# A change to a kernel

A Trainium2 kernel in Tile. Each change is traced through the code before it is run; then its result is given, and at the end why.

## The inputs

The reference program's inputs, by name, type and shape:

~~~text
x: float32 [16, 1024, 128]
adj: float32 [16, 1024, 1024]
nodemask: int32 [16, 1024]
L0_gnn_Wv: float32 [128, 128]
L0_gnn_bv: float32 [128]
L0_gnn_Wk: float32 [128, 128]
L0_gnn_bk: float32 [128]
L0_gnn_Wq: float32 [128, 128]
L0_gnn_bq: float32 [128]
L0_gnn_Wo: float32 [128, 128]
L0_gnn_bo: float32 [128]
L1_gnn_Wr1: float32 [128, 128]
L1_gnn_Wx1: float32 [128, 128]
L1_gnn_b1: float32 [128]
L1_gnn_g1: float32 [128]
L1_gnn_be1: float32 [128]
L1_gnn_Wr2: float32 [128, 128]
L1_gnn_Wx2: float32 [128, 128]
L1_gnn_b2: float32 [128]
L1_gnn_g2: float32 [128]
L1_gnn_be2: float32 [128]
L1_gnn_Wr3: float32 [128, 128]
L1_gnn_Wx3: float32 [128, 128]
L1_gnn_b3: float32 [128]
L1_gnn_g3: float32 [128]
L1_gnn_be3: float32 [128]
L1_gnn_Wl: float32 [384, 128]
L1_gnn_bl: float32 [128]
~~~

## The kernel

This version passes the check below. Parts that the changes do not touch are left out, as marked.

~~~python
from contextlib import ExitStack
import concourse.bass as bass
import concourse.tile as tile
from concourse import mybir
from concourse._compat import with_exitstack
F32 = mybir.dt.float32
BF = mybir.dt.bfloat16
H16 = mybir.dt.float16
I32 = mybir.dt.int32
AF = mybir.ActivationFunctionType
OP = mybir.AluOpType
AX = mybir.AxisListType
P = 128
B, N, D = 16, 1024, 128
NB = N // P
# ... lines 16 to 18 left out
PSUM = bass.MemoryType.PSUM
T = 10
C1 = 256
S = P + C1
ITER = 7
AB = 2
ST = 3
ONE_K = 2.0 ** 40
ZERO_K = 2.0 ** 126
ROUND = 2.0 ** 23
BIG = 4096.0
XW = D + 1
def _advance(gen, n=1):
    for _ in range(n):
        if next(gen, gen) is gen:
            return False
    return True
class Dilation:
    def __init__(self, ctx, tc, adj, accT, ones):
# ... lines 38 to 44 stand in the diff
        def const(name, shape, dtype=F32):
            return own.tile(shape, dtype, name=name, bufs=1)
        jp = const("d_jp", [P, P], I32)
        nc.gpsimd.iota(jp, pattern=[[1, P]], base=0, channel_multiplier=-1)
        self.identf, self.identb, self.identh = (const(f"d_id{i}", [P, P], t) for i, t in enumerate((F32, BF, H16)))
        for t in (self.identf, self.identb, self.identh):
            nc.vector.tensor_scalar(t, jp, 0.0, None, op0=OP.is_equal)
        self.up = const("d_up", [P, P], BF)
        nc.vector.tensor_scalar(self.up, jp, 0.0, None, op0=OP.is_gt)
        self.after = const("d_after", [P, P], BF)
        nc.vector.tensor_scalar(self.after, jp, 0.0, None, op0=OP.is_lt)
        nc.vector.scalar_tensor_tensor(self.after, self.identb, BIG, self.after, op0=OP.mult, op1=OP.add)
        self.onesb = const("d_ones", [P, P], BF)
        nc.vector.memset(self.onesb, 1.0)
        self.onesf = const("d_onesf", [P, P])
# ... lines 60 to 64 left out
        ii = const("d_ii", [P, S], I32)
        nc.gpsimd.iota(ii, pattern=[[1, S]], base=1, channel_multiplier=0)
        self.iota = const("d_iota", [P, S], H16)
        nc.vector.tensor_copy(self.iota, ii)
        mi = const("d_mi", [P, NB], I32)
        nc.gpsimd.iota(mi, pattern=[[P, NB]], base=0, channel_multiplier=1)
# ... lines 71 to 90 left out
        self.slot = const("slot", [P, B, NB], I32)
        self.A = {}
    def load(self, b):
        nc = self.nc
        ab = self.pool.tile([P, NB, N], BF, name="ab", bufs=AB)
        diag = bass.AP(tensor=ab.tensor, offset=ab.offset, ap=[list(ab.ap[0]), [N + P, NB], [1, P]])
        self.A[b] = ab, diag
        for k in range(NB):
            st = self.pool.tile([P, N], F32, name="st", bufs=ST)
            nc.sync.dma_start(st, self.adj[b, k * P:(k + 1) * P, :])
            nc.scalar.activation(ab[:, k, :], st, AF.Exp, bias=self.one_k, scale=ONE_K,
                                 accum_out=self.deg[:, b, k:k + 1])
            junk = self.pool.tile([P, N], BF, name="junk", bufs=1)
            nc.scalar.activation(junk, st, AF.Exp, scale=-ZERO_K, accum_out=self.zeros[:, b, k:k + 1])
            yield
        yield
    def mirror(self, b):
        nc = self.nc
        ab, diag = self.A[b]
        for k in range(NB):
            pt = self.psum.tile([P, NB, P], BF, name="pd")
# ... lines 112 to 120 stand in the diff
        nc.vector.scalar_tensor_tensor(junk, diag, 1.0, self.identb[:, None, :].to_broadcast([P, NB, P]),
                                       op0=OP.mult, op1=OP.mult, accum_out=self.loops[:, b:b + 1])
# ... lines 123 to 129 stand in the diff
        upper = self.pool.tile([P, NB, P], BF, name="du", bufs=1)
        nc.vector.tensor_tensor(upper, diag, self.up[:, None, :].to_broadcast([P, NB, P]), op=OP.mult)
        nc.vector.tensor_scalar(first[:, :, 0], deg, T + 0.5, None, op0=OP.is_lt)
        yield
        pf = self.psum.tile([P, NB, 2], F32, name="pd")
        for k in range(NB):
            for j in range(k):
                nc.tensor.matmul(pf[:, k, :], ab[:, j, k * P:(k + 1) * P], away[:, j, :], start=(j == 0), stop=False)
            nc.tensor.matmul(pf[:, k, :], upper[:, k, :], first[:, k, :], start=(k == 0), stop=True)
            nc.vector.scalar_tensor_tensor(away[:, k, 0:1], pf[:, k, 0:1], T + 0.5, deg[:, k:k + 1],
                                           op0=OP.add, op1=OP.is_gt)
            yield
        later = self.later[:, b % 2]
        nc.vector.scalar_tensor_tensor(later, pf[:, :, 1], -1.0, deg, op0=OP.mult, op1=OP.add)
        yield
    def sort(self, b0):
        nc = self.nc
        small = lambda name, shape, dtype=F32: self.pool.tile(shape, dtype, name=name)
        both = slice(b0, b0 + 2)
        away, later = self.away[b0 // 2 % 2], self.later
        kind = small("kind", [P, 2, 2, NB], BF)
        nc.vector.tensor_scalar(kind[:, :, 0, :], away[:, :, :, 0], -1.0, 1.0, op0=OP.mult, op1=OP.add)
        nc.vector.scalar_tensor_tensor(kind[:, :, 1, :], later, 1.5, away[:, :, :, 0], op0=OP.is_lt, op1=OP.mult)
        count = small("count", [P, 2, 2], BF)
        with nc.allow_low_precision("counts of up to 8"):
            nc.vector.tensor_reduce(count, kind, axis=AX.X, op=OP.add)
        pp = self.psum.tile([P, 5, 2, 2, NB], F32, name="pd")
        nc.tensor.matmul(pp[:, 0], self.up, kind, start=True, stop=False)
        for s in range(1, NB):
            nc.tensor.matmul(pp[:, 0, :, :, s:], self.onesb, kind[:, :, :, :NB - s], start=False, stop=(s == NB - 1))
        nc.tensor.matmul(pp[:, 1, :, :, 0], self.onesb, count, start=True, stop=True)
        yield
        size = self.sizes[:, both, :]
        nc.vector.tensor_copy(size, pp[:, 1, :, :, 0])
        rank = small("rank", [P, 2, 2, NB])
        nc.vector.tensor_copy(rank, pp[:, 0])
        core, second = (size[:, :, i:i + 1].to_broadcast([P, 2, NB]) for i in range(2))
        pos = small("pos", [P, 2, NB])
        tmp = small("tmp", [P, 2, NB])
        nc.vector.tensor_sub(pos, self.node[:, None, :].to_broadcast([P, 2, NB]), rank[:, :, 0, :])
        nc.vector.tensor_sub(pos, pos, rank[:, :, 1, :])
        nc.vector.tensor_add(pos, pos, core)
        nc.vector.scalar_tensor_tensor(tmp, pos, P - 0.5, second, op0=OP.is_gt, op1=OP.mult)
        nc.vector.tensor_add(pos, pos, tmp)
        yield
        base = small("base", [P, 2])
        nc.vector.tensor_scalar(base, size[:, :, 0], float(P), None, op0=OP.max)
        nc.vector.tensor_add(rank[:, :, 1, :], rank[:, :, 1, :], base[:, :, None].to_broadcast([P, 2, NB]))
        for i in range(2):
            nc.vector.tensor_sub(tmp, rank[:, :, i, :], pos)
            nc.vector.tensor_mul(tmp, tmp, kind[:, :, i, :])
            nc.vector.tensor_add(pos, pos, tmp)
        nc.vector.tensor_copy(self.slot[:, both, :], pos)
# ... lines 183 to 200 stand in the diff
        nc.vector.tensor_copy(used, pi[:, 1:2])
        rows = self.pool.tile([P, N], F32, name="st", bufs=ST)
        nc.gpsimd.indirect_dma_start(out=rows, out_offset=None, in_=self.adj.rearrange("b n m -> (b n) m"),
                                     in_offset=bass.IndirectOffsetOnAxis(ap=row[:, 0:1], axis=0))
        yield
        left = self.pool.tile([P, N], H16, name="left", bufs=1)
        nc.vector.tensor_tensor_scan(left[:, ::-1], rows[:, ::-1], rows[:, ::-1], 0.0, op0=OP.add, op1=OP.bypass)
        codes = self.pool.tile([P, N], H16, name="codes", bufs=1)
        nc.vector.scalar_tensor_tensor(codes, rows, 1023.0, left, op0=OP.mult, op1=OP.add)
        yield
        pt = self.psum.tile([P, NB, P], H16, name="pd")
        for k in range(NB):
            nc.tensor.transpose(pt[:, k, :], codes[:, k * P:(k + 1) * P], self.identh)
        turned = self.pool.tile([P, NB, P], H16, name="turned", bufs=1)
        nc.scalar.activation(turned, pt, AF.Copy)
        yield
        pq = self.psum.tile([P, S], F32, name="pd")
        for k in range(NB):
            nc.tensor.matmul(pq, turned[:, k, :], onehot[:, k, :], start=(k == 0), stop=(k == NB - 1))
        yield
        dg = self.pool.tile([P, P], BF, name="dg")
        nc.vector.scalar_tensor_tensor(dg, pq[:, :P], used, self.identf, op0=OP.mult, op1=OP.mult,
                                       accum_out=self.dcode[:, b:b + 1])
        nc.vector.tensor_scalar(self.own[:, b, :], dg, 512.0, None, op0=OP.is_gt)
        nc.vector.scalar_tensor_tensor(self.code[:, b, :P], pq[:, :P], used, self.up, op0=OP.mult, op1=OP.mult)
        nc.scalar.activation(self.code[:, b, P:], pq[:, P:], AF.Copy, scale=used)
        yield
    def solve(self, b0, b1):
        nc = self.nc
        G = b1 - b0
        small = lambda name, bufs=1: self.pool.tile([P, B], F32, name=name, bufs=bufs)[:, :G]
        base, even, big, skip, mid, theta, hit, half = (small(f"s{i}") for i in range(8))
        nc.vector.tensor_scalar(base, self.dcode[:, b0:b1], 0.5, -511.75, op0=OP.mult, op1=OP.add)
# ... lines 234 to 243 left out
        def live(b, cols, width):
            g = b - b0
# ... lines 246 to 248 left out
            nc.vector.tensor_scalar(m2, self.code[:, b, cols], 1.0, hit[:, g:g + 1], op0=OP.add, op1=OP.is_equal)
            nc.vector.tensor_sub(m1, m1, m2)
            return m1
        for it in range(ITER):
            thresholds(y)
            py = self.psum.tile([P, B], F32, name="pd")
            for b in range(b0, b1):
                m = live(b, slice(0, P), P)
                nc.tensor.matmul(py[:, b - b0:b - b0 + 1], m, self.half, start=True, stop=True)
# ... lines 258 to 263 left out
        nc.vector.tensor_tensor(self.moved[:, b0:b1], last, y, op=OP.not_equal)
# ... lines 265 to 268 left out
        nc.vector.tensor_scalar(u, self.dcode[:, b0:b1], -1023.0, None, op0=OP.add)
        nc.vector.tensor_scalar(um1, self.dcode[:, b0:b1], -1024.0, None, op0=OP.add)
        slots = self.pool.tile([P, 2], F32, name="slots", bufs=1)
# ... lines 272 to 274 left out
        for b in range(b0, b1):
            g = b - b0
            m = live(b, slice(0, S), S)
            po = self.psum.tile([P, 2 + 2 * P], F32, name="pd")
            for s in range(2):
                nc.tensor.matmul(po[:, s:s + 1], m[:, P + s * P:P + (s + 1) * P], self.half, start=True, stop=True)
            pl = po[:, 2:2 + P]
# ... lines 282 to 286 left out
            nc.vector.scalar_tensor_tensor(self.ones[:, b, :], po[:, :2], 0.25, valid, op0=OP.is_lt, op1=OP.mult)
            low, l2 = (self.pool.tile([P, P], BF, name=f"low{i}") for i in range(2))
            nc.vector.tensor_scalar(low, pl, um1[:, g:g + 1], thl[:, g:g + 1], op0=OP.add, op1=OP.is_gt)
            nc.vector.tensor_scalar(l2, pl, u[:, g:g + 1], htl[:, g:g + 1], op0=OP.add, op1=OP.is_equal)
            nc.vector.tensor_sub(low, low, l2)
            pa = po[:, 2 + P:]
# ... lines 293 to 300 left out
            nc.vector.reciprocal(rd[:, 1:2], rd[:, 0:1])
            nc.vector.tensor_scalar(acc, acc, rd[:, 1:2], None, op0=OP.mult)
            pt = self.psum.tile([P, P], F32, name="pd")
            nc.tensor.transpose(pt, acc, self.identf)
            nc.scalar.activation(self.accT[:, b, :], pt, AF.Copy)
            yield
    def verdict(self, nodemask, keep, recips):
# ... lines 308 to 317 left out
        nc.vector.tensor_reduce(good[:, 0:1], v, axis=AX.X, op=OP.min)
        w = wide()
        nc.vector.tensor_scalar(w, flat(self.odd), 0.5, None, op0=OP.is_lt)
        nc.vector.tensor_reduce(good[:, 1:2], w, axis=AX.X, op=OP.min)
        for i, (src, limit, op) in enumerate(((self.loops, NB - 0.5, OP.is_gt), (self.sizes[:, :, 0], P + 0.5, OP.is_lt),
# ... lines 323 to 325 left out
            nc.vector.tensor_reduce(good[:, 2 + i:3 + i], w[:, :B], axis=AX.X, op=OP.min)
        nm = self.pool.tile([P, P], I32, name="nm", bufs=1)
        nc.sync.dma_start(nm, nodemask.rearrange("b (k i) -> (b k) i", i=P))
        w = wide()
        nc.vector.tensor_scalar(w, nm, 0.0, None, op0=OP.not_equal)
        nc.vector.tensor_scalar(v, nm, 1.0, None, op0=OP.is_equal)
        nc.vector.tensor_mul(w, w, v)
        nc.vector.tensor_reduce(good[:, 6:7], w, axis=AX.X, op=OP.min)
        w = wide()
        nc.vector.tensor_scalar(w, flat(recips), 1e-37, None, op0=OP.is_gt)
        nc.vector.tensor_scalar(v, flat(recips), 2.0, None, op0=OP.is_lt)
        nc.vector.tensor_mul(w, w, v)
        nc.vector.tensor_reduce(good[:, 7:8], w, axis=AX.X, op=OP.min)
        nc.vector.tensor_reduce(good[:, 8:9], good[:, 0:8], axis=AX.X, op=OP.min)
        bad = self.pool.tile([P, 1], BF, name="bad", bufs=1)
        nc.vector.tensor_scalar(bad, good[:, 8:9], -1.0, 1.0, op0=OP.mult, op1=OP.add)
        pb = self.psum.tile([P, 1], F32, name="pd")
        nc.tensor.matmul(pb, self.onesb, bad, start=True, stop=True)
        flag = keep.tile([P, 1], I32, name="flag")
# ... lines 345 to 347 left out
def gnn_kernel(ctx: ExitStack, tc: tile.TileContext, a, out):
    nc = tc.nc
    with tc.tile_pool(name="verdict", bufs=1) as vp:
# ... lines 351 to 356 left out
def fast(ctx: ExitStack, tc: tile.TileContext, a, out, vp):
# ... lines 358 to 360 left out
    consts = ctx.enter_context(tc.tile_pool(name="consts", bufs=1))
# ... lines 362 to 364 left out
    jp = consts.tile([P, P], I32, name="jp")
    nc.gpsimd.iota(jp, pattern=[[1, P]], base=0, channel_multiplier=-1)
    identf = consts.tile([P, P], F32, name="identf")
    nc.vector.tensor_scalar(identf, jp, 0.0, None, op0=OP.is_equal)
# ... lines 369 to 409 left out
    with tc.tile_pool(name="three", bufs=2) as three:
# ... lines 411 to 414 left out
    def layernorm_T(xt, hn, hT, small, psum, tag, rstd):
        st = small.tile([P, NB, nc.vector.BN_STATS_DIM], F32, name="ln_st")
        mv = small.tile([P, NB, 2], F32, name="ln_mv")
        for k in range(NB):
            nc.vector.bn_stats(st[:, k, :], xt[:, k, :D])
# ... lines 420 to 424 left out
        for k in range(NB):
            nc.vector.tensor_scalar(hn[:, k, :], xt[:, k, :D], mv[:, k, 0:1], rs[:, k:k + 1],
# ... lines 427 to 429 left out
        for g in range(2):
            pt = psum.tile([P, 4, P], F32, name=tag)
            for k in range(4):
                nc.tensor.transpose(pt[:, k, :], hn[:, 4 * g + k, :], identf)
            yield
            nc.scalar.activation(hT[:, 512 * g:512 * g + 512], pt.rearrange("p a b -> p (a b)"), AF.Relu)
        yield
    def rstd_sqrt(var, small):
# ... lines 438 to 440 left out
        nc.vector.reciprocal(rs, sd)
        return rs
    def rstd_newton(var, small):
# ... lines 444 to 447 left out
        nt.tensor_scalar(y.bitcast(I32), ve.bitcast(I32), -0.5, float(0x5F3759DF), op0=OP.mult, op1=OP.add)
        for _ in range(3):
# ... lines 450 to 454 left out
    with ExitStack() as s1:
        dil = Dilation(s1, tc, adj, accT, kept)
        att = s1.enter_context(tc.tile_pool(name="att", bufs=2))
        aps = s1.enter_context(tc.tile_pool(name="aps", bufs=2, space=PSUM))
        recips = consts.tile([P, B, NB], F32, name="recips")
        X, Q, K, V = {}, {}, {}, {}
        def load_x(b):
            X[b] = att.tile([P, NB, XW], F32, name="xt", bufs=5)
            nc.sync.dma_start(X[b][:, :, :D], x_in[b].rearrange("(k p) d -> p k d", p=P))
            nc.vector.tensor_copy(X[b][:, :, D], dil.node)
        def project(b):
            xt = X[b]
            hn = att.tile([P, NB, D], F32, name="hn", bufs=1)
            hT = att.tile([P, N], F32, name="hT", bufs=1)
            yield from layernorm_T(xt, hn, hT, att, aps, "pm", rstd_newton)
            Q[b] = att.tile([P, N], F32, name="qT")
            K[b] = att.tile([P, N], F32, name="kT")
            vT = att.tile([P, N], F32, name="hn", bufs=1)
            V[b] = att.tile([P, NB, D + 1], F32, name="vw")
            nc.vector.memset(V[b][:, :, D], 1.0)
            for w, bias, o in ((wq, bq, Q[b]), (wk, bk, K[b]), (wv, bv, vT)):
                for g in range(2):
                    pp = aps.tile([P, 512], F32, name="pm")
                    nc.tensor.matmul(pp, w, hT[:, 512 * g:512 * g + 512], start=True, stop=True)
                    yield
                    nc.scalar.activation(o[:, 512 * g:512 * g + 512], pp, AF.Relu, bias=bias)
            for g in range(2):
                pp = aps.tile([P, 4, P], F32, name="pm")
                for k in range(4):
                    j = 4 * g + k
                    nc.tensor.matmul(pp[:, k, :], vT[:, j * P:(j + 1) * P], wo, start=True, stop=True)
                yield
                nc.vector.tensor_add(V[b][:, 4 * g:4 * g + 4, :D], pp, bo[:, None, :].to_broadcast([P, 4, P]))
            yield
        def scores(b, g, k):
            p = aps.tile([P, 512], F32, name="ps")
            c = slice(512 * g, 512 * g + 512)
            nc.tensor.matmul(p, K[b][:, k * P:(k + 1) * P], Q[b][:, c], start=True, stop=True)
            e = att.tile([P, 512], F32, name="e", bufs=16)
# ... lines 494 to 539 stand in the diff
            next(g)
            AB_[b] = dil.A[b][0]
            yield
            yield from g
        def drain(*gens):
            gens = list(gens)
            while gens:
                gens = [g for g in gens if _advance(g)]
        load_x(0)
# ... lines 549 to 569 stand in the diff
        work = s2.enter_context(tc.tile_pool(name="work", bufs=2))
        ps = s2.enter_context(tc.tile_pool(name="ps", bufs=2, space=PSUM))
        bufs = [big.tile([P, B, N], F32, name=f"h{i}") for i in range(2)]
        stats = big.tile([P, B * 2, nc.vector.BN_STATS_DIM], F32, name="stats")
        nodes = big.tile([P, B, NB], I32, name="nodes")
        def load_x2(b):
            xt = work.tile([P, NB, XW], F32, name="xt")
            nc.sync.dma_start(xt, x2_d[b].rearrange("(k p) d -> p k d", p=P))
            return xt
        def mix(k, b, hT):
            ph = ps.tile([P, 3, P], F32, name="ph")
            for s in range(3):
                nc.tensor.matmul(ph[:, s, :], hT[:, s * P:(s + 1) * P], wr[k], start=True, stop=True)
            hr = work.tile([P, 3, P], F32, name="hr")
            nc.scalar.activation(hr[:, 0, :], ph[:, 0, :], AF.Copy)
            for s in range(2):
                nc.scalar.activation(hr[:, s + 1, :], ph[:, s + 1, :], AF.Copy, scale=kept[:, b, s:s + 1])
            po = ps.tile([P, NB, P], F32, name="po")
            for g in range(2):
                nc.tensor.matmul(po[:, 4 * g:4 * g + 4, :].rearrange("p a b -> p (a b)"), ones3, bs[k],
                                 start=True, stop=False)
            for i in range(NB - 1, -1, -1):
                nc.tensor.matmul(po[:, i, :], hT[:, i * P:(i + 1) * P], wx[k], start=False, stop=(i == 4))
            nc.tensor.matmul(po[:, 0, :], accT[:, b, :], hr[:, 0, :], start=False, stop=False)
            for s in (1, 2):
                nc.tensor.matmul(po[:, s, :], identf, hr[:, s, :], start=False, stop=(s == 2))
            return po
        def normed(po):
            sq = work.tile([P, NB, P], F32, name="sq", bufs=1)
            for g in range(2):
                nc.scalar.activation(sq[:, 4 * g:4 * g + 4, :], po[:, 4 * g:4 * g + 4, :], AF.Square)
            n = work.tile([P, 4, NB], F32, name="nrm")
            nc.vector.tensor_reduce(n[:, 0], sq, axis=AX.X, op=OP.add)
            nc.vector.tensor_scalar(n[:, 1], n[:, 0], NORM_EPS2, None, op0=OP.max)
            nc.scalar.activation(n[:, 2], n[:, 1], AF.Sqrt)
            nc.vector.reciprocal(n[:, 3], n[:, 2])
            ob = work.tile([P, NB, P], F32, name="ob")
            for g in range(2):
                c = slice(4 * g, 4 * g + 4)
                nc.vector.tensor_mul(ob[:, c, :], po[:, c, :], n[:, 3, c, None].to_broadcast([P, 4, P]))
            return ob
        def turn(b, ob, dst):
            for g in range(2):
                pt = ps.tile([P, 4, P], F32, name="pt")
                for k in range(4):
                    nc.tensor.transpose(pt[:, k, :], ob[:, 4 * g + k, :], identf)
                d = dst[:, b, 512 * g:512 * g + 512]
                nc.scalar.activation(d, pt.rearrange("p a b -> p (a b)"), AF.Relu)
                nc.vector.bn_stats(stats[:, 2 * b + g, :], d)
        def batchnorm(k):
# ... lines 620 to 622 left out
            nc.vector.reciprocal(m[:, 3:4], m[:, 2:3])
# ... lines 624 to 631 left out
        def enter(b):
            xt = XT.pop(b)
            nc.vector.tensor_copy(nodes[:, b, :], xt[:, :, D])
            hn = work.tile([P, NB, D], F32, name="hn", bufs=1)
            hT = work.tile([P, N], F32, name="hT")
            for _ in layernorm_T(xt, hn, hT, work, ps, "pt", rstd_sqrt):
# ... lines 638 to 641 left out
        prev = None
        hT = enter(0)
        for b in range(B):
            po = mix(0, b, hT)
            if b + 1 < B:
                hT = enter(b + 1)
            if prev:
                turn(*prev)
            prev = (b, normed(po), bufs[0])
        turn(*prev)
        for k in (1, 2):
# ... lines 653 to 657 left out
            prev = None
            for b in range(B):
                hT = H.pop(b)
                po = mix(k, b, hT)
                if k == 2:
                    xt = XT.pop(b)
                    first = bufs[0][:, b, :]
                    PZ = []
                    for g in range(2):
# ... lines 667 to 672 left out
                        PZ.append(pz)
                if prev:
                    turn(*prev)
                if k == 2:
                    rows = first.rearrange("p (a b) -> p a b", a=NB)
                    for g in range(2):
                        nc.vector.tensor_add(rows[:, 4 * g:4 * g + 4, :], PZ[g], xt[:, 4 * g:4 * g + 4, :D])
# ... lines 680 to 683 left out
                prev = (b, normed(po), bufs[1])
            turn(*prev)
# ... lines 686 to 689 left out
        for b in range(B):
            hT = H.pop(b)
# ... lines 692 to 709 left out
def general(ctx: ExitStack, tc: tile.TileContext, a, out):
# ... lines 711 to 713 left out
    consts = ctx.enter_context(tc.tile_pool(name="consts", bufs=1))
    dram = ctx.enter_context(tc.tile_pool(name="dram", bufs=1, space=bass.MemoryType.DRAM))
    x2_d = [dram.tile([P, NB, D], F32, name=f"x2_d{b}") for b in range(B)]
    keep_d = [dram.tile([NB, B, P, P], BF, name=f"keep_d{s}") for s in range(NB)]
    adjT_d = [[dram.tile([P, NB, 512], F32, name=f"adjT_d{b}_{h}") for h in range(2)] for b in range(B)]
    jp = consts.tile([P, P], I32, name="jp")
    nc.gpsimd.iota(jp, pattern=[[1, P]], base=0, channel_multiplier=-1)
    identf = consts.tile([P, P], F32, name="identf")
    nc.vector.tensor_scalar(identf, jp, 0.0, None, op0=OP.is_equal)
    identb = consts.tile([P, P], BF, name="identb")
    nc.vector.tensor_scalar(identb, jp, 0.0, None, op0=OP.is_equal)
# ... lines 725 to 749 left out
    def layernorm_T(xt, hn, hT, small, psum, tag):
# ... lines 751 to 761 left out
        nc.vector.reciprocal(rs, sd)
# ... lines 763 to 767 left out
        for g in range(2):
            pt = psum.tile([P, 4, P], F32, name=tag)
            for k in range(4):
                nc.tensor.transpose(pt[:, k, :], hn[:, 4 * g + k, :], identf)
            yield
            nc.scalar.activation(hT[:, 512 * g:512 * g + 512], pt.rearrange("p a b -> p (a b)"), AF.Relu)
        yield
    with ExitStack() as s1:
        dil = s1.enter_context(tc.tile_pool(name="dil", bufs=1))
        dsm = s1.enter_context(tc.tile_pool(name="dsm", bufs=2))
        att = s1.enter_context(tc.tile_pool(name="att", bufs=2))
        dps = s1.enter_context(tc.tile_pool(name="dps", bufs=1, space=bass.MemoryType.PSUM))
        aps = s1.enter_context(tc.tile_pool(name="aps", bufs=2, space=bass.MemoryType.PSUM))
        zero = dil.tile([P, P], BF, name="zero")
        nc.vector.memset(zero, 0.0)
        same = dil.tile([P, B], F32, name="same")
        nc.vector.tensor_reduce(same, identf.rearrange("p (s b) -> p b s", b=B), axis=AX.X, op=OP.add)
        num_w = dil.tile([P, P], BF, name="num_w")
        nc.vector.tensor_scalar(num_w.rearrange("p (s b) -> p s b", b=B),
                                same[:, None, :].to_broadcast([P, NB, B]), U, None, op0=OP.mult)
        off_w = dil.tile([P, P], BF, name="off_w")
        nc.vector.scalar_tensor_tensor(off_w, jp, 0.0, num_w, op0=OP.is_gt, op1=OP.mult)
        seg = dil.tile([P, NB], F32, name="seg")
        nc.vector.tensor_reduce(seg, identf.rearrange("p (s b) -> p s b", b=B), axis=AX.X, op=OP.add)
        thr = dil.tile([P, NB], F32, name="thr")
        nc.vector.tensor_scalar(thr, seg, -1.5, 2.0, op0=OP.mult, op1=OP.add)
        qn = dil.tile([P, N], F32, name="qn")
        nmi = att.tile([P, N], I32, name="nmi", tag="hn", bufs=1)
        for s in range(NB):
            nc.sync.dma_start(nmi[16 * s:16 * s + 16, :], nodemask)
        nc.vector.tensor_scalar(qn, nmi, 0.0, 2048.0 * U2, op0=OP.is_equal, op1=OP.mult)
        nc.vector.tensor_scalar(qn, qn, HALF_Q * U2, None, op0=OP.add)
        nmr = att.tile([P, P], I32, name="nmr", tag="oT")
        nc.sync.dma_start(nmr, nodemask.rearrange("b (k i) -> (b k) i", i=P))
        nmf = att.tile([P, P], F32, name="nmf", tag="o")
        nc.vector.tensor_copy(nmf, nmr)
        pt = aps.tile([P, P], F32, name="pm")
        nc.tensor.transpose(pt, nmf, identf)
        nc.vector.tensor_copy(mfc, pt)
        W = {}
        def load_rows(I, c):
            if c == 0:
                W[I] = dil.tile([P, P, P], BF, name="W", bufs=2)
            stg = dil.tile([P, 8, P], F32, name="stg", bufs=3)
# ... lines 812 to 816 left out
        def load_keep(J, c):
            KC[c] = dil.tile([P, 16, P], BF, name="kc", bufs=3)
            src = keep_d[J].rearrange("I b j m -> (I b) j m")
            nc.sync.dma_start(KC[c][:16 * J], src[:16 * J, 16 * c:16 * c + 16, :])
        def step(I, r):
# ... lines 822 to 839 left out
            nc.vector.tensor_scalar(e, cm, first, None, op0=OP.is_equal)
# ... lines 841 to 846 left out
        def flip(I, g):
            if g == 0:
                KT[I] = dil.tile([P, P, P], BF, name="kt")
            pt = dps.tile([P, 8, P], BF, name="pt")
            for k in range(8):
                nc.tensor.transpose(pt[:, k, :], W[I][:, 8 * g + k, :], identb)
            nc.scalar.activation(KT[I][:, :, 8 * g:8 * g + 8], pt.rearrange("j m p -> j p m"), AF.Identity,
                                 scale=-1.0, bias=1.0)
        def store_keep(I):
            for s in list(range(I + 1, NB)) + list(range(I + 1)):
# ... lines 857 to 879 left out
        def load_adj(t):
            ad = att.tile([P, N], F32, name="adj", bufs=3)
            nc.sync.dma_start(ad, adj[t // NB, (t % NB) * P:(t % NB + 1) * P, :])
            return ad
        def load_x(b):
            xt = att.tile([P, NB, D], F32, name="xt")
            nc.sync.dma_start(xt, x_in[b].rearrange("(k p) d -> p k d", p=P))
            return xt
        def attention():
            NT = B * NB
            AD = {t: load_adj(t) for t in range(2)}
            XT = {0: load_x(0)}
            NM = {}
            def mask_bias(t):
                NM[t] = att.tile([P, N], F32, name="nb")
                nc.gpsimd.tensor_scalar(NM[t], AD[t], 1.0, NEG, op0=OP.subtract, op1=OP.mult)
            mask_bias(0)
            for b in range(B):
                xt = XT.pop(b)
                if b + 1 < B:
                    XT[b + 1] = load_x(b + 1)
                hn = att.tile([P, NB, D], F32, name="hn", bufs=1)
                hT = att.tile([P, N], F32, name="hT", bufs=1)
                yield from layernorm_T(xt, hn, hT, att, aps, "pm")
                qT = att.tile([P, N], F32, name="qT", bufs=1)
                kT = att.tile([P, N], F32, name="kT", bufs=1)
                v = att.tile([P, NB, D], F32, name="v", bufs=1)
                for w, bias, o in ((wq, bq, qT), (wk, bk, kT)):
                    for g in range(2):
                        pp = aps.tile([P, 512], F32, name="pm")
                        nc.tensor.matmul(pp, w, hT[:, 512 * g:512 * g + 512], start=True, stop=True)
                        yield
                        nc.scalar.activation(o[:, 512 * g:512 * g + 512], pp, AF.Relu, bias=bias)
                for g in range(2):
                    pp = aps.tile([P, 4, P], F32, name="pm")
# ... lines 915 to 919 left out
                    nc.scalar.activation(v[:, 4 * g:4 * g + 4, :], pp, AF.Relu)
                E, S = {}, {}
                def scores(q):
                    t = b * NB + q
                    if t + 2 < NT:
                        AD[t + 2] = load_adj(t + 2)
                    lg = att.tile([P, N], F32, name="lg")
                    ps = []
                    for g in range(2):
                        p = aps.tile([P, 512], F32, name="ps")
                        nc.tensor.matmul(p, qT[:, q * P:(q + 1) * P], kT[:, 512 * g:512 * g + 512],
                                         start=True, stop=True)
                        ps.append(p)
# ... lines 933 to 937 left out
                    nc.gpsimd.tensor_add(lg, lg, NM.pop(t))
                    AD.pop(t)
# ... lines 940 to 942 left out
                    m = att.tile([P, 4], F32, name="m", bufs=3)
                    nc.vector.tensor_reduce(m[:, 0:1], lg, axis=AX.X, op=OP.max, negate=True)
                    nc.scalar.activation(lg, lg, AF.Exp, bias=m[:, 0:1], accum_out=m[:, 1:2])
                    E[q], S[q] = lg, m
                def values(q):
                    lg, m = E.pop(q), S.pop(q)
                    eT = att.tile([P, NB, P], F32, name="eT")
                    for g in range(2):
                        pe = aps.tile([P, 4, P], F32, name="pe")
                        for k in range(4):
                            j = 4 * g + k
                            nc.tensor.transpose(pe[:, k, :], lg[:, j * P:(j + 1) * P], identf)
                        yield
                        nc.scalar.activation(eT[:, 4 * g:4 * g + 4, :], pe, AF.Copy)
                    nc.vector.reciprocal(m[:, 2:3], m[:, 1:2])
                    po = aps.tile([P, P], F32, name="pm")
                    for j in range(NB):
                        nc.tensor.matmul(po, v[:, j, :], eT[:, j, :], start=(j == 0), stop=(j == NB - 1))
                    yield
                    oT = att.tile([P, P], F32, name="oT")
                    nc.scalar.activation(oT, po, AF.Copy)
                    pw = aps.tile([P, P], F32, name="pm")
                    nc.tensor.matmul(pw, oT, wo, start=True, stop=True)
                    yield
                    o = att.tile([P, P], F32, name="o")
                    nc.vector.scalar_tensor_tensor(o, pw, m[:, 2:3], bo, op0=OP.mult, op1=OP.add)
                    nc.vector.scalar_tensor_tensor(xt[:, q, :], o, 0.0, xt[:, q, :], op0=OP.max, op1=OP.add)
                for q in range(NB + 1):
                    if q < NB:
                        yield from scores(q)
                    if q:
                        yield from values(q - 1)
# ... lines 975 to 977 left out
        at = attention()
        live, done = True, 0
        for i, _ in enumerate(dilation()):
            while live and done < pieces * (i + 1) // N:
                live = _advance(at)
                done += 1
        while live:
            live = _advance(at)
    with ExitStack() as s2:
        keepp = s2.enter_context(tc.tile_pool(name="keepp", bufs=1))
        work = s2.enter_context(tc.tile_pool(name="work", bufs=2))
        psw = s2.enter_context(tc.tile_pool(name="psw", bufs=2, space=bass.MemoryType.PSUM))
        rT = keepp.tile([P, B, N], F32, name="rT")
        stats = keepp.tile([P, B * 2, nc.vector.BN_STATS_DIM], F32, name="stats")
        def project(hT, w):
            hr = work.tile([P, NB, P], F32, name="hr")
            for g in range(2):
                pp = psw.tile([P, 4, P], F32, name="pm")
                for k in range(4):
                    j = 4 * g + k
                    nc.tensor.matmul(pp[:, k, :], hT[:, j * P:(j + 1) * P], w, start=True, stop=True)
                nc.vector.tensor_copy(hr[:, 4 * g:4 * g + 4, :], pp)
            return hr
        def self_term(po, k, hT, g):
            nc.tensor.matmul(po, wx[k], hT[:, 512 * g:512 * g + 512], start=False, stop=True)
        def squares(k, po, sq, ob, g):
            c = slice(512 * g, 512 * g + 512)
            nc.scalar.activation(ob[:, c], po, AF.Identity, bias=bs[k])
            nc.gpsimd.tensor_mul(sq[:, c], ob[:, c], ob[:, c])
        def row_scale(b, sq):
# ... lines 1008 to 1010 left out
            n = work.tile([P, 4, NB], F32, name="nrm")
            nc.vector.tensor_scalar(n[:, 0], pq, NORM_EPS2, None, op0=OP.max)
            nc.scalar.activation(n[:, 1], n[:, 0], AF.Sqrt)
            nc.vector.reciprocal(n[:, 2], n[:, 1])
            nc.vector.tensor_mul(n[:, 3], n[:, 2], mfc[:, b * NB:(b + 1) * NB])
            return n[:, 3]
        def finish(b, ob, sc):
            for g in range(2):
# ... lines 1019 to 1025 left out
                nc.scalar.activation(rT[:, b, c], ob[:, c], AF.Relu)
                nc.vector.bn_stats(stats[:, 2 * b + g, :], rT[:, b, c])
        def batchnorm(k):
# ... lines 1029 to 1031 left out
            nc.vector.reciprocal(m[:, 3:4], m[:, 2:3])
# ... lines 1033 to 1036 left out
        with ExitStack() as s3:
            r1 = s3.enter_context(tc.tile_pool(name="r1", bufs=2))
            ps1 = s3.enter_context(tc.tile_pool(name="ps1", bufs=2, space=bass.MemoryType.PSUM))
            def load_batch(b):
# ... lines 1041 to 1043 left out
                xt = r1.tile([P, NB, D], F32, name="xt")
# ... lines 1045 to 1051 left out
            A = {t: load_a(t) for t in range(2)}
            batch = {0: load_batch(0)}
            prev = None
            for b in range(B):
                kb, xt = batch.pop(b)
                if b + 1 < B:
                    batch[b + 1] = load_batch(b + 1)
                hn = r1.tile([P, NB, D], F32, name="hn", bufs=1)
                hT = r1.tile([P, N], F32, name="hT", bufs=1)
                for _ in layernorm_T(xt, hn, hT, r1, psw, "pm"):
                    pass
                hr = project(hT, wr[0])
                ob = work.tile([P, N], F32, name="ob")
                sq = work.tile([P, N], F32, name="sq", bufs=1)
                AN = {}
                def rows(s):
                    t = b * NB + s
                    if t + 2 < B * NB:
                        A[t + 2] = load_a(t + 2)
# ... lines 1071 to 1077 left out
                    nc.vector.scalar_tensor_tensor(an, A.pop(t), 1.0, kk, op0=OP.mult, op1=OP.mult,
                                                   accum_out=dg[:, 0:1])
                    nc.vector.tensor_scalar(dg[:, 1:2], dg[:, 0:1], 1.0, None, op0=OP.max)
                    nc.vector.reciprocal(dg[:, 2:3], dg[:, 1:2])
                    nc.gpsimd.tensor_scalar(an, an, dg[:, 2:3], 1.0, op0=OP.mult, op1=OP.mult)
                    AN[s] = an
                def turn(s, aT):
                    an = AN.pop(s)
                    c = (s % 4) * P
                    for g in range(2):
                        pt = psw.tile([P, 4, P], F32, name="pt")
                        for k in range(4):
                            nc.tensor.transpose(pt[:, k, :], an[:, 4 * g + k, :], identf)
                        nc.scalar.activation(aT[:, 4 * g:4 * g + 4, c:c + P], pt, AF.Copy)
                rows(0)
                for s in range(NB):
                    if s + 1 < NB:
                        rows(s + 1)
                    if s == 1 and prev:
                        finish(*prev)
# ... lines 1098 to 1100 left out
                    if s % 4 == 3:
                        g = s // 4
                        nc.scalar.dma_start(adjT_d[b][g], aT)
                        po = ps1.tile([P, 512], F32, name="po")
                        for j in range(NB):
                            nc.tensor.matmul(po, hr[:, j, :], aT[:, j, :], start=(j == 0), stop=False)
                        self_term(po, 0, hT, g)
                        squares(0, po, sq, ob, g)
                prev = (b, ob, row_scale(b, sq))
            finish(*prev)
        with ExitStack() as s3:
            r2 = s3.enter_context(tc.tile_pool(name="r2", bufs=2))
            ps2 = s3.enter_context(tc.tile_pool(name="ps2", bufs=2, space=bass.MemoryType.PSUM))
# ... lines 1114 to 1116 left out
                at_ = r2.tile([P, 4, 512], F32, name="at", bufs=4)
# ... lines 1118 to 1123 left out
            def output_part(k, hT, b, use):
                for g in range(2):
                    pz = psw.tile([P, 4, P], F32, name="pt")
# ... lines 1127 to 1135 left out
            for k in (1, 2):
# ... lines 1137 to 1139 left out
                hr = project(hT, wr[k])
                prev = None
                for b in range(B):
                    ob = work.tile([P, N], F32, name="ob")
                    sq = work.tile([P, N], F32, name="sq", bufs=1)
                    for g in range(2):
                        po = ps2.tile([P, 512], F32, name="po")
                        for q in range(2):
# ... lines 1148 to 1150 left out
                            at_ = AT.pop(i)
                            for j in range(4):
                                nc.tensor.matmul(po, hr[:, 4 * q + j, :], at_[:, j, :],
                                                 start=(q == 0 and j == 0), stop=False)
                        self_term(po, k, hT, g)
                        squares(k, po, sq, ob, g)
                        if g == 0 and prev:
                            finish(*prev)
                    output_part(k - 1, hT, b, z_set if k == 1 else z_add)
                    if b + 1 < B:
                        hT = head(b + 1, s, t)
                        hr = project(hT, wr[k])
                    prev = (b, ob, row_scale(b, sq))
                finish(*prev)
            s, t = batchnorm(2)
            for b in range(B):
                xt = r2.tile([P, NB, D], F32, name="xt")
# ... lines 1168 to 1181 left out
def kernel(**inputs):
    import numpy as np
    import concourse.bacc as bacc
    from concourse.bass_utils import run_bass_kernel_spmd
# ... lines 1186 to 1192 left out
    out = nc.dram_tensor("out_dram", (B, N, D), F32, kind="ExternalOutput").ap()
# ... lines 1194 to 1197 left out
~~~

## The check

Each version is built for the chip and then run in the instruction-level simulator with its race detector on. The run must end, and the outputs must be finite and agree with the reference within bounds. A version can fail by a data race, a semaphore race, a deadlock, NaN or inf, wrong values, a read of memory that it has not written, or a refusal by the build. The simulator fills memory that was never written with NaN and refuses most reads of bytes that still belong to an earlier tile. Tile gives a tile its slot at its first write; tiles of one tag take their slots in the order in which the code first writes them, while other ready work may be reordered; a deadlock over slots is found when the kernel is built.

## Change 1, to the kernel above

~~~diff
--- before.py
+++ after.py
@@ -38,7 +38,7 @@
         self.nc, self.adj = tc.nc, adj
         nc = self.nc
         self.accT, self.ones = accT, ones
-        self.sorted = 0
+        self.pick = {}
         self.pool = ctx.enter_context(tc.tile_pool(name="dil", bufs=2))
         self.psum = ctx.enter_context(tc.tile_pool(name="dps", bufs=2, space=PSUM))
         own = self.pool
@@ -112,9 +112,10 @@
             for j in range(k + 1):
                 nc.tensor.transpose(pt[:, j, :], ab[:, j, k * P:(k + 1) * P], self.identb)
             junk = self.pool.tile([P, NB, P], BF, name="junkv", bufs=1)
-            nc.vector.scalar_tensor_tensor(junk[:, :k + 1].rearrange("p a b -> p (a b)"),
-                                           pt[:, :k + 1].rearrange("p a b -> p (a b)"), 1.0,
-                                           ab[:, k, :(k + 1) * P], op0=OP.mult, op1=OP.not_equal,
+            n = (k + 1) * P // 2
+            nc.vector.scalar_tensor_tensor(junk.rearrange("p a b -> p (a b)")[:, :n],
+                                           pt.rearrange("p a b -> p (a b)").bitcast(I32)[:, :n], 1.0,
+                                           ab[:, k, :].bitcast(I32)[:, :n], op0=OP.mult, op1=OP.not_equal,
                                            accum_out=self.odd[:, b, k:k + 1])
             yield
         junk = self.pool.tile([P, NB, P], BF, name="junkv", bufs=1)
@@ -123,7 +124,7 @@
         yield
     def bound(self, b):
         nc = self.nc
-        ab, diag = self.A.pop(b)
+        ab, diag = self.A[b]
         deg = self.deg[:, b, :]
         first = self.first[b % 2]
         away = self.away[b // 2 % 2][:, b % 2]
@@ -183,18 +184,19 @@
         nc.vector.tensor_add(tmp, kind[:, :, 0, :], kind[:, :, 1, :])
         pick = small("pick", [P, 2, NB])
         nc.vector.scalar_tensor_tensor(pick, pos, 1.0, tmp, op0=OP.add, op1=OP.mult)
-        self.pick = pick
+        self.pick[b0] = pick
         yield
     def gather(self, b):
         nc = self.nc
         onehot = self.pool.tile([P, NB, S], H16, name="onehot", bufs=1)
         for k in range(NB):
-            nc.vector.tensor_scalar(onehot[:, k, :], self.iota, self.pick[:, b % 2, k:k + 1], None, op0=OP.is_equal)
+            nc.vector.tensor_scalar(onehot[:, k, :], self.iota, self.pick[b - b % 2][:, b % 2, k:k + 1], None, op0=OP.is_equal)
             if k % 4 == 3:
                 yield
         pi = self.psum.tile([P, 2], F32, name="pd")
         for k in range(NB):
             nc.tensor.matmul(pi, onehot[:, k, :P], self.node1[:, k, :], start=(k == 0), stop=(k == NB - 1))
+        yield
         row = self.pool.tile([P, 1], I32, name="row")
         nc.vector.tensor_scalar(row, pi[:, 0:1], float(b * N), None, op0=OP.add)
         used = self.pool.tile([P, 1], F32, name="used")
@@ -494,46 +496,45 @@
             nc.scalar.activation(e, p, AF.Exp)
             nc.vector.tensor_mul(e, e, AB_[b][:, k, c])
             return e
-        def values(b, g, E, r):
-            po = aps.tile([P, 2, D + 1], F32, name="po")
-            for i in range(2):
-                q = 2 * r + i
-                for k in range(NB):
-                    nc.tensor.matmul(po[:, i, :], E[k][:, q * P:(q + 1) * P], V[b][:, k, :],
-                                     start=(k == 0), stop=(k == NB - 1))
-            q = 4 * g + 2 * r
-            rec = recips[:, b, q:q + 2]
-            nc.vector.reciprocal(rec, po[:, :, D])
-            o = att.tile([P, 2, D], F32, name="o")
-            for i in range(2):
-                nc.vector.tensor_scalar(o[:, i, :], po[:, i, :D], 0.0, rec[:, i:i + 1], op0=OP.max, op1=OP.mult)
-            x = X[b][:, q:q + 2, :D]
-            nc.vector.tensor_add(x, x, o)
+        def values(b, g, E, i):
+            if i % 2 == 0:
+                values.po = aps.tile([P, 2, D + 1], F32, name="po")
+            po = values.po
+            for k in range(NB):
+                nc.tensor.matmul(po[:, i % 2, :], E[k][:, i * P:(i + 1) * P], V[b][:, k, :],
+                                 start=(k == 0), stop=(k == NB - 1))
+            if i % 2:
+                q = 4 * g + i - 1
+                rec = recips[:, b, q:q + 2]
+                nc.vector.reciprocal(rec, po[:, :, D])
+                o = att.tile([P, 2, D], F32, name="o")
+                for h in range(2):
+                    nc.scalar.activation(o[:, h, :], po[:, h, :D], AF.Relu, scale=rec[:, h:h + 1])
+                x = X[b][:, q:q + 2, :D]
+                nc.vector.tensor_add(x, x, o)
         def store(b):
             for k in range(NB):
                 scatter(x2_d[b], dil.slot[:, b, k:k + 1], X[b][:, k, :], f"x2_{b}")
                 if k % 2:
                     yield
             X.pop(b)
-        def graph(i):
+        def ordered(b):
+            yield from dil.bound(b)
+            if b % 2:
+                yield from dil.sort(b - 1)
+        def beside(i):
             if i + 1 < B:
-                yield from load_adj(i + 1)
+                yield project(i + 1), 23
+                yield load_adj(i + 1), 9
             if i < B:
-                yield from dil.mirror(i)
-                yield from dil.bound(i)
-            if i % 2 and i < B:
-                yield from dil.sort(i - 1)
-            if i % 2 == 0 and i:
-                yield from dil.gather(i - 2)
-                yield from store(i - 2)
-                yield from dil.gather(i - 1)
-            if i % 2 and i > 1:
-                yield from store(i - 2)
-            if i == B - 3:
-                yield from dil.solve(0, B - 4)
-            if i == B:
-                yield from store(B - 1)
-                yield from dil.solve(B - 4, B)
+                yield dil.mirror(i), 9
+                yield ordered(i), 14 if i % 2 else 10
+            if i >= 2:
+                yield dil.gather(i - 2), 7
+                yield store(i - 2), 4
+            if 11 <= i < 13:
+                yield (solve_a if i == 11 else solve_b), 40
+        solve_a = solve_b = dil.solve(0, 8)
         AB_ = {}
         def load_adj(b):
             g = dil.load(b)
@@ -549,21 +550,30 @@
         load_x(1)
         drain(load_adj(0), project(0))
         prev = None
+        TICKS = 4 * NB
         for i in range(B + 1):
             if i + 2 < B:
                 load_x(i + 2)
-            beside = [project(i + 1)] if i + 1 < B else []
-            beside.append(graph(i))
+            work = list(beside(i))
+            tick = 0
+            def pace():
+                nonlocal tick
+                for gen, n in work:
+                    _advance(gen, (tick + 1) * n // TICKS - tick * n // TICKS)
+                tick += 1
             for g in range(2):
                 E = []
                 for k in range(NB):
                     if i < B:
                         E.append(scores(i, g, k))
-                    if prev and k % 4 == 3:
-                        values(*prev, k // 4)
-                    beside = [w for w in beside if _advance(w, 2)]
+                    pace()
+                    if prev and k % 2:
+                        values(*prev, k // 2)
+                    pace()
                 prev = (i, g, E) if i < B else None
-            drain(*beside)
+            drain(*(gen for gen, _ in work))
+        drain(dil.gather(B - 1), store(B - 1))
+        drain(dil.solve(8, B))
         flag = dil.verdict(a["nodemask"], vp, recips)
     with ExitStack() as s2:
         big = s2.enter_context(tc.tile_pool(name="big", bufs=1))
~~~

### Trace

1. The diff, hunk by hunk.
- `__init__`: `self.sorted = 0` becomes `self.pick = {}`.
- `mirror`: the symmetry test reads PSUM `pt` (tag `pd`) and `ab` as int32 pairs, `n = (k + 1) * P // 2`, writes BF `junk` (tag `junkv`), accumulates into `self.odd`.
- `bound`: `self.A.pop(b)` becomes `self.A[b]`.
- `sort` and `gather`: `pick` is kept per pair (tag `pick`, bufs 2); a `yield` now follows the `pi` matmuls.
- `values`: one query block per call, `po` shared by two calls, ScalarE `Relu` with `scale=rec` replaces the VectorE `tensor_scalar`.
- `graph` becomes `ordered` and `beside`: the generators run side by side; `gather` and `store` take `i - 2`; `solve(0, 8)` is listed at i = 11 and 12.
- Main loop: `pace()` over 32 ticks; `gather(15)`, `store(15)` and `solve(8, B)` come after the loop.

2. Are the bitcast operands legal and written? k = 0 gives n = 64 and k = 7 gives n = 512. A 1024-element bf16 row holds 512 words, so k = 7 fills it exactly. The reads cover `pt[:, 0..k]`, written by the k + 1 transposes above. `ab[:, k, :]` starts at byte 2048·k, a multiple of 4. One tensor input is in PSUM, which is allowed. The Trainium skill, page "DVE: scalar operands, raw-bit mode, write accounting and state across instructions", says the accumulator read fails a type check on int32 tensors. Here `junk` is BF and `self.odd` is declared in lines left out; it was the accumulator before, and the int32 views are stream inputs. A refusal is possible but does not follow from the printed lines.

3. Does the comparison keep its meaning? The ALU is fp32, so int32 words round to 24 bits. For entries 0 and 1 in bf16 the words are 0, 0x3F80, 0x3F800000 and 0x3F803F80. The last two differ by 16256, and the fp32 spacing near 2^30 is at most 128, so they stay distinct. Both sides convert alike, so a symmetric matrix still sums to 0.

4. `self.A` in the first trip. `load_adj` does `next(g)` and then reads `dil.A[b][0]`. `mirror(i)` and `bound(i)` each read `self.A[i]`, which no longer vanishes, so both find it in any order.

5. Is `ab` (bufs 2) or `hT` caught in a cycle? `load(i + 1)` advances first at tick 3 (4·9//32 = 1) and needs the slot of `ab[i-1]`. Its readers `scores`, `mirror` and `bound` of i − 1 were all written in the previous trip. `project(i + 1)` first writes `vw` (bufs 2) on its 13th advance, at tick 18. It needs the slot of `V[i-1]`, last read by `values` at k = 7 of g = 0, after tick 14. The `memset` is therefore traced after that reader, and the reader needs only `E`, `V[i-1]`, `po` and `o`. No wait leads back to the `memset`, and Tile may reorder ready work.

6. Tag `xt`, bufs 5. At trip i, `load_x(i + 2)` is written while X[i−2] to X[i+1] are live: five tiles. `store(i − 3)` was drained in trip i − 1, so a slot is free. The last `values` of batch i − 2 ran in trip i − 1, before `store(i − 2)`. For b = 14, trip 16 stores it. For b = 15, `values` runs at trip 16, g = 0, and the store follows the loop.

7. `pick`, `slot`, `away`, `later`. `sort(0)` runs in trip 1; `gather(0)` runs in trip 2 and `gather(1)` in trip 3, beside `sort(2)`. `pick[2]` takes the second slot. `pick[4]` in trip 5 needs the slot of `pick[0]`, done in trip 3. `gather(15)` reads `pick[14]`, written in trip 15. `bound` and `sort` stay in sequence inside `ordered`.

8. `values`. i = 0 allocates `po` and accumulates in columns 0 to 128; i = 1 uses columns 129 to 257, 1032 bytes in one bank. The second `start` clears the bits after group 0 has ended, and the data stays. q = 4g + i − 1 gives 0, 2, 4, 6, as before. `Relu(scale·po)` equals `max(po, 0)·rec` for positive `rec`. Tag `e` has 16 slots: at k = 0 of the new group the 8 + 8 limit needs slots of the group before `prev`, whose readers ended already.

9. Tag `pd`, bufs 2, now shared by interleaved generators. Which tiles stay open across a `yield`? `pf` is open for all of `bound`; `pi`, `pt` and `pq` in `gather` for one gap each; `pp` in `sort` for one gap. `mirror` opens and closes its `pt` within a step. A cycle needs two open tiles whose remaining work depends on a later `pd` tile.
Trip 2: `mirror` advances at ticks 3, 7, 10, 14, 17, 21, 24, 28, 31. `ordered` advances at 3, 6, 9, 12 and on, so `pf` opens at 6. `gather` advances at 4, 9, 13, 18, 22, 27, 31, so `pi` opens at 13. At tick 14 `mirror` asks for a third tile while `pf` and `pi` hold both slots.

10. Does that close a cycle? `pi` is released by `row` and `used`, traced at tick 18, which depend only on `pi`. Their own slots, tags `row` and `used`, are free. Tile schedules ready work out of trace order, so they run, and the mirror tile gets the slot. The same holds at tick 27: gather's `pt` is closed by `turned` in the same step. `pq` opens at 31, after `mirror`'s last step, and its reads in the next step, from `dg` to `code`, free it. The rest of `pf` needs `ab`, `away`, `first`, `deg` and `upper`, whose earlier tile is long released. The tag `junkv` (bufs 1) chains mirror steps only. Tag `st` (bufs 3): `rows` waits on `pi`, and load's later `st` tiles queue behind it, but `pi` does not depend on them.

11. `solve(0, 8)`. It reads `code` and `dcode` of batches 0 to 7, written by `gather(7)` in trip 9, before trip 11. `drain` exhausts the generator in trip 11, so `solve_b` in trip 12 is empty and `_advance` returns False. `py` may stay open across yields in lines left out; its matmuls need only `live` tiles, not `pd`. `solve(8, 16)` follows `gather(15)`. `self.sorted` has no printed reader; any use would lie in lines left out.

12. Weighing. No fault follows from the printed lines. The riskiest places are the third `pd` request at tick 14, closed by `nc.vector.tensor_scalar(row, pi[:, 0:1], ...)` and the `used` copy depending on `pi` alone, and the int32 inputs beside `accum_out`, whose output `junk` stays BF. A slot deadlock is the first alternative and a type refusal the second. The forecast is a pass.

Verdict before the run: it passes the check (chance of passing: 57 in 100).

### Result

The version deadlocked.

~~~text
DeadlockException: Deadlock detected!
Tile pd_1420 (needed by I-1421, InstMatmult from kernel.py::113) is waiting for a slot of tag 'pd' (without tag= or offset=, a tile's tag is its name) of pool 'dps' (bufs=2); all of that tag's slots are held by pd_1308, pd_1401.
If the tiles on a line above must be live at the same time, raise bufs= for their tag or give some of them another tag.
  line 1204, in kernel: with tile.TileContext(nc) as tc:
~~~

## Trying a fix

Step 9 names this request: `pd_1420` is likely the `k = 3` tile of `mirror`, with `pd_1308` likely `pf` and `pd_1401` likely `pi`, left open by the new `yield`. `gather` must close `pi` and `pq` in one step; `solve` beside `pf` needs a third slot.

~~~diff
--- before.py
+++ after.py
@@ -41,5 +41,5 @@
         self.pick = {}
         self.pool = ctx.enter_context(tc.tile_pool(name="dil", bufs=2))
-        self.psum = ctx.enter_context(tc.tile_pool(name="dps", bufs=2, space=PSUM))
+        self.psum = ctx.enter_context(tc.tile_pool(name="dps", bufs=3, space=PSUM))
         own = self.pool
         def const(name, shape, dtype=F32):
@@ -197,5 +197,4 @@
         for k in range(NB):
             nc.tensor.matmul(pi, onehot[:, k, :P], self.node1[:, k, :], start=(k == 0), stop=(k == NB - 1))
-        yield
         row = self.pool.tile([P, 1], I32, name="row")
         nc.vector.tensor_scalar(row, pi[:, 0:1], float(b * N), None, op0=OP.add)
@@ -220,5 +219,4 @@
         for k in range(NB):
             nc.tensor.matmul(pq, turned[:, k, :], onehot[:, k, :], start=(k == 0), stop=(k == NB - 1))
-        yield
         dg = self.pool.tile([P, P], BF, name="dg")
         nc.vector.scalar_tensor_tensor(dg, pq[:, :P], used, self.identf, op0=OP.mult, op1=OP.mult,
@@ -499,5 +497,5 @@
         def values(b, g, E, i):
             if i % 2 == 0:
-                values.po = aps.tile([P, 2, D + 1], F32, name="po")
+                values.po = aps.tile([P, 2, D + 1], F32, name="po", bufs=1)
             po = values.po
             for k in range(NB):
~~~

At most `pf` or `pp`, one tile left open by `solve`, and one tile closed within its step now need `pd` slots, so three suffice. The banks stay at eight: three for `pd`, two each for `pm` and `ps`, one for `po`. `values` closes each `po` before it asks for the next. The left-out yields of `solve` and `layernorm_T`, and int32 inputs or values not yet run, remain the risks. A pass is likelier than not. Chance of passing: 74 in 100.

The patched version passed the check.

The pass shows that the four edits together clear the deadlock; no run tested one alone, and the patched version was not run on a chip. The patch cures the fault. It gives up the new pause after `pi`, an older one after `pq`, and the second `po` slot. That `pf` and `pi` are the holders rests on a count of names. That `solve` needs a third slot is a guess at left-out yields.

## Why change 1 failed

The rule comes from the message: tiles of one tag that are live together need as many slots. Every access that frees a holder is written after the request: the remaining `pf` matmuls behind the waiting transpose, with the VectorE reads of `pf` that follow them up to `later`, and `row` and `used` behind mirror's test of `pt`. The message does not say why the scheduler did not move them forward. Before the change, `graph` chained these users with `yield from`.

On a chip. The build stops while the instructions are being ordered, so no program exists and nothing reaches a chip.

The trace in hindsight. Step 9's tick lists recount correctly. Step 10 dismissed its finding: "Tile schedules ready work out of trace order, so they run, and the mirror tile gets the slot." The check says only that ready work may be reordered; the step took that as a promise that `row` and `used`, written at tick 18, would pass instructions written at tick 14. Step 12 ranked the finding below a pass.

Step 5 leaned on the same assumption, and its tick for the `vw` memset depends on yields in lines left out; the pace `project(i + 1), 23` stands in the patched version too. Step 9 wrongly lists gather's `pt` as open across a `yield`: `turned` reads it first, as step 10 says. Step 9's test, "A cycle needs two open tiles whose remaining work depends on a later `pd` tile", was too narrow: `row`, `used` and the rest of `pf` take no data from mirror's `pt`, and the build still deadlocked.

Step 10 puts `pq` at tick 31, which holds for change 1. Removing only the pause after `pi` would move `pq` to tick 27, before mirror's advance at tick 28 and with `pf` still open; the patch avoids this by closing `pq` in its step. No step of the trace counted `pd` tiles with `solve` interleaved in trip 11.

To carry over. When generators that share one pool tag go from running in sequence to being interleaved, count that tag's tiles open at each point of the written order. In a `tc.manual_schedule()` region, if the count exceeds `bufs` and the holders' last readers are written on their engines behind the new request or behind work that needs it, expect a slot deadlock at build time and do not count on reordering to clear it.
